# A change to a kernel

A Trainium2 kernel in Tile. Each change is traced through the code before it is run; then its result is given, and at the end why.

## The inputs

From the reference program:

~~~python
kernel_name = 'mk_cond_resid_d2_seqx_r8_4ef627'
~~~

The reference program's inputs, by name, type and shape:

~~~text
x: float32 [64, 32, 512]
itok_B_0_15: int32 [64]
itok_Bx16_0_63: int32 [64, 16]
itok_B_207_1644: int32 [64]
L0_cond_weights: float32 [16, 32, 32]
L1_cond_Wq: float32 [4096, 512]
L1_cond_Wk: float32 [1024, 512]
L1_cond_Wv: float32 [1024, 512]
L1_cond_Wo: float32 [512, 4096]
L1_cond_q_norm_w: float32 [128]
L1_cond_k_norm_w: float32 [128]
L1_cond_k_cache: float32 [64, 32, 8, 128]
L1_cond_v_cache: float32 [64, 32, 8, 128]
~~~

## The kernel

This version passes the check below. Parts that the changes do not touch are left out, as marked.

~~~python
import math
from contextlib import ExitStack
import numpy as np
import concourse.bass as bass
import concourse.tile as tile
from concourse import mybir
from concourse.masks import make_identity
from concourse._compat import with_exitstack
F32 = mybir.dt.float32
I32 = mybir.dt.int32
AF = mybir.ActivationFunctionType
ALU = mybir.AluOpType
AX = mybir.AxisListType
PSUM = bass.MemoryType.PSUM
DRAM = bass.MemoryType.DRAM
P = 128
B, S, HID = 64, 32, 512
D, HQ, HK = 128, 32, 8
REP = HQ // HK
PAGES, PSIZE, NPP = 64, 32, 16
L = NPP * PSIZE
LK = L + S
NCOND = 16
BT = P // S
NT = B // BT
NHH = 2
GH = HK // NHH
QH = GH * REP
KC = HID // P
VC = L // P
THETA = 10000.0
EPS = 1e-6
SCALE = 1.0 / math.sqrt(D)
NEG = -1e30
PSLOT = P // PSIZE
TWO_PI = 2.0 * math.pi
C1 = 6.28125
C2 = float((np.float32(TWO_PI - C1).view(np.uint32) & np.uint32(0xFFFFF000)).view(np.float32))
C3 = TWO_PI - C1 - C2
ROUND = 12582912.0
PI_IN = 3.1415925
ZROW = PAGES * PSIZE
DIRECT = BT + 2
PARTS = 4
WARM = 24
TRIG = 2
DEN_LOW, DEN_HIGH = 1e-15, 1e15
@with_exitstack
def cond_resid_paged_attention_kernel(
    ctx: ExitStack,
    tc: tile.TileContext,
    x: bass.AP,
    cond: bass.AP,
    lens: bass.AP,
    lens_row: bass.AP,
    pages: bass.AP,
# ... lines 57 to 68 left out
):
    nc = tc.nc
    HD = D // 2
    const = ctx.enter_context(tc.tile_pool(name="const", bufs=1))
    dram = ctx.enter_context(tc.tile_pool(name="dram", bufs=1, space=DRAM))
# ... lines 74 to 77 left out
    cond_sb = const.tile([P, NT], I32, tag="cond", name="cond_sb")
    nc.sync.dma_start(cond_sb, cond)
    lens_sb = const.tile([P, NT], I32, tag="lens", name="lens_sb")
    nc.scalar.dma_start(lens_sb, lens)
    freq = const.tile([P, HD], F32, tag="freq", name="freq")
    nc.scalar.dma_start(freq, inv_freq.partition_broadcast(P))
    norm_w = {}
    for name, src in (("q", qn_w), ("k", kn_w)):
        norm_w[name] = const.tile([P, D], F32, tag=f"norm_{name}", name=f"norm_{name}")
        nc.scalar.dma_start(norm_w[name], src.partition_broadcast(P))
    pages_sb = const.tile([B, NPP], I32, tag="pages", name="pages_sb")
    nc.scalar.dma_start(pages_sb, pages)
    lens_all_i = const.tile([P, B], I32, tag="lens_all_i", name="lens_all_i")
    nc.scalar.dma_start(lens_all_i, lens_row.partition_broadcast(P))
    part_i = const.tile([P, 1], I32, tag="part_i", name="part_i")
    nc.gpsimd.iota(part_i, pattern=[[0, 1]], base=0, channel_multiplier=1)
    ident = const.tile([P, P], F32, tag="ident", name="ident")
    make_identity(nc, ident)
    row_i = const.tile([P, 1], I32, tag="row_i", name="row_i")
    nc.vector.tensor_scalar(row_i, part_i, S - 1, None, ALU.bitwise_and)
    row = const.tile([P, 1], F32, tag="row", name="row")
    nc.vector.tensor_copy(row, row_i)
    cond_idx = const.tile([P, NT], I32, tag="cond_idx", name="cond_idx")
    nc.vector.tensor_scalar(cond_idx, cond_sb, float(S), row, ALU.mult, ALU.add)
    part = const.tile([P, 1], F32, tag="part", name="part")
    nc.vector.tensor_copy(part, part_i)
    v_idx = const.tile([P, B, VC], I32, tag="v_idx", name="v_idx")
    valid = const.tile([P, DIRECT, VC], F32, tag="valid", name="valid")
    v_row = const.tile([P, DIRECT * VC], I32, tag="v_row", name="v_row")
    pos = const.tile([P, NT], F32, tag="pos", name="pos")
    lens_all = const.tile([P, B], F32, tag="lens_all", name="lens_all")
    cos = const.tile([P, NT, HD], F32, tag="cos", name="cos")
    sin = const.tile([P, NT, HD], F32, tag="sin", name="sin")
    half_pi = const.tile([P, 1], F32, tag="half_pi", name="half_pi")
    minus_half = const.tile([P, GH], F32, tag="minus_half", name="minus_half")
    table_one = const.tile([P, ZROW // P * GH], F32, tag="table_one", name="table_one")
    rden = const.tile([P, NHH * NT * BT, GH], F32, tag="rden", name="rden")
    key_no = {}
    def positions():
        nc.vector.memset(half_pi, math.pi / 2)
        nc.vector.memset(minus_half, -0.5)
        nc.vector.tensor_copy(pos, lens_sb)
        nc.vector.tensor_scalar(pos, pos, row, None, ALU.add)
    def angles(t0, tmp):
        t1 = t0 + TRIG
        n = TRIG * HD
        ang, turns, red = (tmp[:, i, :] for i in range(3))
        nc.vector.tensor_tensor(
            ang.rearrange("p (t f) -> p t f", f=HD),
            freq.unsqueeze(1).to_broadcast([P, TRIG, HD]),
            pos[:, t0:t1].unsqueeze(2).to_broadcast([P, TRIG, HD]),
            ALU.mult,
        )
        nc.vector.tensor_scalar(turns, ang, 1.0 / TWO_PI, ROUND, ALU.mult, ALU.add)
        nc.vector.tensor_scalar(turns, turns, ROUND, None, ALU.subtract)
        nc.vector.scalar_tensor_tensor(red, turns, -C1, ang, ALU.mult, ALU.add)
        nc.vector.scalar_tensor_tensor(red, turns, -C2, red, ALU.mult, ALU.add)
        nc.vector.scalar_tensor_tensor(red, turns, -C3, red, ALU.mult, ALU.add)
        nc.vector.tensor_scalar(red, red, PI_IN, -PI_IN, ALU.min, ALU.max)
        nc.scalar.activation(sin[:, t0:t1, :].rearrange("p t f -> p (t f)"), red, AF.Sin)
        nc.scalar.activation(turns, red, AF.Abs)
        nc.scalar.activation(
            cos[:, t0:t1, :].rearrange("p t f -> p (t f)"),
            turns,
            AF.Sin,
            bias=half_pi,
            scale=-1.0,
        )
    def keys_there(to, n):
        for c in range(VC):
            nc.vector.tensor_scalar(to[:, :, c], lens_all[:, 0:n], key_no[c], None, ALU.is_gt)
    def cached_rows(pages_at):
        row2 = const.tile([P, 1], F32, tag="row2", name="row2")
        nc.vector.tensor_scalar(row2, row, float(NHH), None, ALU.mult)
        nc.vector.tensor_scalar(
            v_row,
            pages_at[:, 0 : DIRECT * VC],
            float(PSIZE * NHH),
            row2,
            ALU.mult,
            ALU.add,
        )
        nc.vector.tensor_copy(lens_all, lens_all_i)
        for c in range(VC):
            key_no[c] = const.tile([P, 1], F32, tag=f"key{c}", name=f"key{c}")
            nc.vector.tensor_scalar_add(key_no[c], part, float(c * P))
        keys_there(valid, DIRECT)
    def table_rows(pages_at, there, at):
        keys_there(there.rearrange("p (b c) -> p b c", c=VC), B)
        past = const.tile([P, 1], F32, tag="past", name="past")
        nc.vector.tensor_scalar_add(past, row, -float(ZROW))
        nc.vector.tensor_scalar(at, pages_at, float(PSIZE), past, ALU.mult, ALU.add)
        nc.vector.tensor_tensor(at, at, there, ALU.mult)
        nc.vector.tensor_scalar_add(
            v_idx.rearrange("p b c -> p (b c)"), at, float(ZROW)
        )
    x1t_d = [
        dram.tile([P, KC * P], F32, tag=f"x1t_d{t}", name=f"x1t_d{t}") for t in range(NT)
    ]
    v_tab = [
        dram.tile([ZROW + 1, GH * (D + 1)], F32, tag=f"v_tab{hh}", name=f"v_tab{hh}")
        for hh in range(NHH)
    ]
    acc_d = [dram.tile([P, HID], F32, tag=f"acc_d{t}", name=f"acc_d{t}") for t in range(NT)]
    def run(exact):
        with ExitStack() as pools:
            steps_of(exact, pools)
    def steps_of(exact, pools):
        def pool(name, bufs, **kw):
            return pools.enter_context(
                tc.tile_pool(name=f"{name}_{int(exact)}", bufs=bufs, **kw)
            )
        wpool = pool("weights", 1)
        kv = pool("kv", 1 if exact else 2)
        act = pool("act", 2)
        work = pool("work", 2)
# ... lines 194 to 203 left out
        uid = f"x{int(exact)}"
        v_bufs = [
            wpool.tile([P, VC, GH, D + 1], F32, tag=f"v{i}", name=f"v{i}_{uid}")
            for i in range(2)
        ]
        vn_bufs = [
            wpool.tile([P, GH, D + 1], F32, tag=f"vn{i}", name=f"vn{i}_{uid}")
            for i in range(2)
        ]
        last = {}
        wt = {}
        def load_w(kind, hh, g=0):
            if kind == "q":
                src = wq[:, (hh * QH + g * REP) * D : (hh * QH + (g + 1) * REP) * D]
            elif kind == "o":
                src = wo[(hh * QH + g * REP) * D : (hh * QH + (g + 1) * REP) * D, :]
            else:
                src = (wk if kind == "k" else wv)[:, hh * GH * D : (hh + 1) * GH * D]
            t = wpool.tile(
                [P, 4, 512], F32, tag=f"w{kind}{g}", name=f"w{kind}{g}_{hh}_{uid}"
            )
            wt[kind, hh, g] = t
            if kind == "o" and not exact:
                src = src.rearrange("(h j p) e -> h p j e", h=REP, p=S)
                for h in range(REP):
                    nc.sync.dma_start(t[h * S : (h + 1) * S, :, :], src[h])
                return
            nc.sync.dma_start(t, src.rearrange("(c p) e -> p c e", p=P))
        def load_cond_weights(t):
            w_sel = work.tile([P, S], F32, tag="w_sel", name=f"w_sel_{t}_{uid}")
            nc.gpsimd.indirect_dma_start(
                out=w_sel,
                out_offset=None,
                in_=w_cond,
                in_offset=bass.IndirectOffsetOnAxis(ap=cond_idx[:, t : t + 1], axis=0),
            )
            return w_sel
        def load_x(t):
            xt = work.tile([P, HID], F32, tag="acc", name=f"xt_{t}_{uid}", bufs=3)
            nc.sync.dma_start(xt, x[t * P : (t + 1) * P, :])
            return xt, load_cond_weights(t)
        last_k = []
        def load_k(hh, b):
            k_raw = kv.tile([P, NPP, GH, PSIZE], F32, tag="k_t", name=f"k_t_{hh}_{b}_{uid}")
            with ExitStack() as order:
                if exact and last_k:
                    order.enter_context(tc.issue_after(last_k[0]))
                _, page = nc.values_load_multi_w_load_instructions(
                    pages_sb[b : b + 1, :],
                    engines=[mybir.EngineType.SP],
                    min_val=0,
                    max_val=PAGES - 1,
                    skip_runtime_bounds_check_because="a block table names pages of the cache",
                )
            for j in range(NPP):
                ins = nc.sync.dma_start(
                    k_raw[:, j, :, :].rearrange("p g r -> p (g r)"),
                    kt[hh, bass.ds(page[j], 1)].rearrange("o d e -> (o d) e"),
                )
            last_k[:] = [ins.ins]
            return k_raw
        def mask_v(b, c, raw, eng=None):
            v_t, ok = v_bufs[b % 2], valid[:, b, c : c + 1]
            if eng is nc.scalar:
                nc.scalar.activation(v_t[:, c, :, 0:D], raw, AF.Copy, scale=ok)
            else:
                nc.vector.tensor_scalar(v_t[:, c, :, 0:D], raw, ok, None, ALU.mult)
            nc.vector.tensor_copy(v_t[:, c, :, D], ok.to_broadcast([P, GH]))
        def load_v(hh, b):
            v_t = v_bufs[b % 2]
            if not exact and not hh and b < DIRECT:
                if b < BT:
                    own = wpool.tile([P, VC, GH, D], F32, tag=f"wo{b}", name=f"raw_{b}")
                for c in range(VC):
                    if b < BT:
                        raw = own[:, c, :, :]
                    else:
                        raw = work.tile([P, GH, D], F32, tag="raw", name=f"raw_{b}_{c}")
                    nc.gpsimd.indirect_dma_start(
                        out=raw.rearrange("p g d -> p (g d)"),
                        out_offset=None,
                        in_=vc,
                        in_offset=bass.IndirectOffsetOnAxis(
                            ap=v_row[:, b * VC + c : b * VC + c + 1], axis=0
                        ),
                    )
                    if b >= BT:
                        mask_v(b, c, raw)
                return v_t if b >= BT else (v_t, own)
            for c in range(VC):
                nc.gpsimd.indirect_dma_start(
                    out=v_t[:, c, :, :].rearrange("p g d -> p (g d)"),
                    out_offset=None,
                    in_=v_tab[hh],
                    in_offset=bass.IndirectOffsetOnAxis(ap=v_idx[:, b, c : c + 1], axis=0),
                )
            return v_t
        def table_ones(hh):
            nc.sync.dma_start(
                v_tab[hh][0:ZROW, :].rearrange("(p k) (g e) -> p k g e", p=P, g=GH)[
                    :, :, :, D : D + 1
                ],
                table_one.rearrange("p (k g e) -> p k g e", g=GH, e=1),
            )
        def table_part(hh, i):
            rows = slice(i * ZROW // PARTS, (i + 1) * ZROW // PARTS)
            nc.sync.dma_start(
                v_tab[hh][rows, :].rearrange("n (g e) -> n g e", g=GH)[:, :, 0:D],
                vc.rearrange("(n h) (g d) -> h n g d", h=NHH, g=GH)[hh, rows],
            )
        def zero_row(hh):
            zeros = work.tile([1, GH * (D + 1)], F32, tag="raw", name=f"zeros{hh}")
            nc.vector.memset(zeros, 0.0)
            nc.sync.dma_start(v_tab[hh][ZROW : ZROW + 1, :], zeros)
        class Step:
            def __init__(self, n):
                self.n, self.hh, self.t = n, n // NT, n % NT
                self.name = f"{n}_{uid}"
                self.qt = {}
        def x1_a(st, mix=True):
            nonlocal x_next
            t = st.t
            if st.hh:
                st.acc = work.tile([P, HID], F32, tag="acc", name=f"acc_{st.name}", bufs=3)
                nc.sync.dma_start(st.acc, acc_d[t])
                st.x1t = work.tile([P, KC, P], F32, tag="x1t", name=f"x1t_{st.name}", bufs=1)
                nc.sync.dma_start(st.x1t.rearrange("p c q -> p (c q)"), x1t_d[t])
                return
            st.acc, w_sel = x_next
            st.bd = bd = work.tile([P, P], F32, tag="bd", name=f"bd_{st.name}")
            nc.gpsimd.memset(bd, 0.0)
            for i in range(BT):
                blk = slice(i * S, (i + 1) * S)
                nc.vector.tensor_copy(bd[blk, blk], w_sel[blk, :])
            if mix:
                x1_c(st)
            if t + 1 < NT and exact:
                x_next = load_x(t + 1)
        def x1_c(st):
            pm = ps_p.tile([P, 512], F32, tag="pp", name=f"pmix_{st.name}")
            nc.tensor.matmul(pm, st.bd, st.acc, start=True, stop=True)
            nc.vector.tensor_tensor(st.acc, pm, st.acc, ALU.add)
        def x1_b(st):
            if st.hh:
                return
            pm = ps_p.tile([P, KC, P], F32, tag="pp", name=f"px1t_{st.name}")
            for c in range(KC):
                nc.tensor.transpose(pm[:, c, :], st.acc[:, c * P : (c + 1) * P], ident)
            st.x1t = work.tile([P, KC, P], F32, tag="x1t", name=f"x1t_{st.name}", bufs=1)
            nc.scalar.copy(st.x1t, pm)
            nc.sync.dma_start(x1t_d[st.t], st.x1t.rearrange("p c q -> p (c q)"))
        def rot_tables(st):
            st.rot = {}
            c, s = cos[:, st.t, :], sin[:, st.t, :]
            for name, w in norm_w.items():
                cw = work.tile(
                    [P, 2, HD],
                    F32,
                    tag=f"cw_{name}",
                    name=f"cw_{name}_{st.name}",
                    bufs=1,
                )
                sw = work.tile(
                    [P, 2, HD],
                    F32,
                    tag=f"sw_{name}",
                    name=f"sw_{name}_{st.name}",
                    bufs=1,
                )
                w1, w2 = w[:, 0:HD], w[:, HD:D]
                nc.gpsimd.tensor_tensor(cw[:, 0, :], w1, c, ALU.mult)
                nc.gpsimd.tensor_tensor(cw[:, 1, :], w2, c, ALU.mult)
                nc.vector.scalar_tensor_tensor(
                    sw[:, 0, :], w2, -1.0, s, ALU.mult, ALU.mult
                )
                nc.gpsimd.tensor_tensor(sw[:, 1, :], w1, s, ALU.mult)
                st.rot[name] = cw, sw
        def project(st, w, name):
            pp = ps_p.tile([P, 512], F32, tag="pp", name=name)
            for c in range(KC):
                nc.tensor.matmul(
                    pp, st.x1t[:, c, :], w[:, c, :], start=(c == 0), stop=(c == KC - 1)
                )
            return pp
        def norm_rope(st, pp, name, kind):
            cw, sw = st.rot[kind]
            p4 = pp.rearrange("p (h e f) -> p h e f", h=4, e=2)
            sq = work.tile([P, 4, D], F32, tag="w2", name=f"sq_{name}", bufs=1)
            nc.scalar.activation(
                sq.rearrange("p h d -> p (h d)"), pp, AF.Square, scale=1.0 / math.sqrt(D)
            )
            ms = small.tile([P, 4], F32, tag="ms", name=f"ms_{name}")
            nc.vector.tensor_reduce(ms, sq, AX.X, ALU.add)
            nc.vector.tensor_scalar_add(ms, ms, EPS)
            rs = small.tile([P, 4], F32, tag="rs", name=f"rs_{name}")
            last["pool"] = nc.gpsimd.tensor_tensor(rs, ms, minus_half, ALU.pow).ins
            r = work.tile([P, 4, 2, HD], F32, tag="w1", name=f"rope_{name}")
            u = work.tile([P, 4, 2, HD], F32, tag="w2", name=f"ropeu_{name}", bufs=1)
            nc.vector.tensor_tensor(
                r.rearrange("p h e f -> p h (e f)"),
                pp.rearrange("p (h d) -> p h d", h=4),
                cw.rearrange("p e f -> p (e f)").unsqueeze(1).to_broadcast([P, 4, D]),
                ALU.mult,
            )
            for e in range(2):
# ... lines 409 to 420 left out
        def transposed(rd, name):
            pt = ps_p.tile([P, 4, P], F32, tag="pp", name=f"pt_{name}")
            for h in range(4):
                nc.tensor.transpose(pt[:, h, :], rd[:, h, :], ident)
            return pt
        def k_a(st):
            if st.n > 1 or exact:
                rot_tables(st)
            name = f"k_{st.name}"
            pp = project(st, wt["k", st.hh, 0], f"pp_{name}")
            st.k_rope = norm_rope(st, pp, name, "k")
        def k_b(st):
            pt = transposed(st.k_rope, f"k_{st.name}")
            st.kn = act.tile([P, GH, P], F32, tag="kn", name=f"kn_{st.name}")
            nc.scalar.copy(st.kn, pt)
        def v_a(st):
            pp = project(st, wt["v", st.hh, 0], f"pp_v_{st.name}")
            st.vn = vn_bufs[st.n % 2]
            nc.scalar.copy(st.vn[:, :, 0:D], pp.rearrange("p (g d) -> p g d", g=GH))
        def q_a(st, g):
            name = f"q_{st.name}_{g}"
            pp = project(st, wt["q", st.hh, g], f"pp_{name}")
            st.qt[g] = norm_rope(st, pp, name, "q")
        def q_b(st, g):
            pt = transposed(st.qt[g], f"q_{st.name}_{g}")
            qt = act.tile([P, BT, REP, S], F32, tag=f"qt{g}", name=f"qt_{st.name}_{g}")
            nc.scalar.copy(
                qt.rearrange("p b h s -> p h b s"),
                pt.rearrange("p h (b s) -> p h b s", b=BT),
            )
            st.qt[g] = qt
        def out_proj(st):
            po = ps_p.tile([P, HID], F32, tag="pp", name=f"pout_{st.name}")
            for i in range(QH):
                nc.tensor.matmul(
                    po,
                    st.ot[:, i, :],
                    wt["o", st.hh, i // 4][:, i % 4, :],
                    start=(i == 0),
                    stop=(i == QH - 1),
                )
            nc.vector.tensor_tensor(st.acc, po, st.acc, ALU.add)
            if exact or st is steps[-1]:
                store(st)
        def store(st):
            nc.sync.dma_start(
                out[st.t * P : (st.t + 1) * P, :] if st.hh else acc_d[st.t], st.acc
            )
        def new_ot(st):
            st.ot = act.tile([P, QH, P], F32, tag="ot", name=f"ot_{st.name}", bufs=1)
        class Batch:
            def __init__(self, st, bt):
                self.st, self.bt = st, bt
                self.n = st.n * BT + bt
                self.name = f"{st.name}_{bt}"
                self.b = st.t * BT + bt
                self.k_raw = load_k(st.hh, self.b)
                self.k, self.pr = {}, {}
            def load_values(self):
                self.v_t = load_v(self.st.hh, self.b)
                if isinstance(self.v_t, tuple):
                    self.v_t, raw = self.v_t
                    for c in range(VC):
                        mask_v(self.b, c, raw[:, c, :, :])
        def queries(ba, g):
            return ba.st.qt[g][:, ba.bt].rearrange("p h s -> p (h s)")
        def head_keys(ba, g, eng=None):
            k = work.tile([P, NPP, PSIZE], F32, tag="kh", name=f"kh_{ba.name}_{g}", bufs=4)
            if eng is nc.scalar:
                nc.scalar.copy(k, ba.k_raw[:, :, g, :])
            else:
                last["dve"] = nc.vector.tensor_copy(k, ba.k_raw[:, :, g, :]).ins
            ba.k[g] = k.rearrange("p j r -> p (j r)")
        def scores(ba, g):
            ps = ps_s.tile([P, VC, P], F32, tag="ps", name=f"ps_{ba.name}_{g}")
            for c in range(VC):
                nc.tensor.matmul(
                    ps[:, c, :],
                    ba.k[g][:, c * P : (c + 1) * P],
                    queries(ba, g),
                    start=True,
                    stop=True,
                )
            pr = work.tile([P, VC, P], F32, tag="pr", name=f"pr_{ba.name}_{g}", bufs=3)
            last["act"] = nc.scalar.activation(pr, ps, AF.Exp, scale=SCALE).ins
            ba.pr[g] = pr
        def new_scores(st):
            ps = ps_p.tile([P, GH, P], F32, tag="pp", name=f"psn_{st.name}")
# ... lines 509 to 518 left out
            st.pn = work.tile([P, GH, P], F32, tag="pn", name=f"pn_{st.name}", bufs=1)
            nc.scalar.activation(st.pn, ps, AF.Exp, scale=SCALE)
        def new_values(st, g0):
            if g0 == 0:
                st.nv = work.tile(
                    [P, BT, GH, D + 1], F32, tag="nv", name=f"nv_{st.name}", bufs=1
                )
            pv = [
                ps_p.tile([P, 2, D + 1], F32, tag="pp", name=f"pnv_{st.name}_{g0}_{bt}")
                for bt in range(BT)
            ]
            for i in range(2):
                for bt in range(BT):
                    own = slice(bt * S, (bt + 1) * S)
                    nc.tensor.matmul(
                        pv[bt][:, i, :],
                        st.pn[own, g0 + i, :],
                        st.vn[own, g0 + i, :],
                        start=True,
                        stop=True,
                    )
            for bt in range(BT):
                nc.scalar.copy(st.nv[:, bt, g0 : g0 + 2, :], pv[bt])
        def values(ba, g):
            if g % 2 == 0:
                ba.po = ps_o.tile([P, 2, D + 1], F32, tag="po", name=f"po_{ba.name}_{g}")
            for c in range(VC):
                nc.tensor.matmul(
                    ba.po[:, g % 2, :],
                    ba.pr[g][:, c, :],
                    ba.v_t[:, c, g, :],
                    start=(c == 0),
                    stop=(c == VC - 1),
                )
            if g == 0:
                ba.o = work.tile([P, GH, D], F32, tag="o", name=f"o_{ba.name}", bufs=1)
            if g % 2:
                both = slice(g - 1, g + 1)
                t = ba.st.nv[:, ba.bt, both, :]
                nc.vector.tensor_tensor(t, ba.po, t, ALU.add)
                rd = rden[:, ba.n, both]
                nc.vector.reciprocal(rd, t[:, :, D])
                nc.vector.tensor_tensor(
                    ba.o[:, both, :],
                    t[:, :, 0:D],
                    rd.unsqueeze(2).to_broadcast([P, 2, D]),
                    ALU.mult,
                )
        def turn(ba):
            nc.vector.transpose(
                ba.st.ot[:, :, ba.bt * S : (ba.bt + 1) * S],
                ba.o.rearrange("p g (j d) -> p (g j) d", d=S),
            )
        def exact_batch(ba, key_no):
            st, bt = ba.st, ba.bt
            ba.load_values()
            vn_b = kv.tile([S, GH, D + 1], F32, tag="vn_b", name=f"vn_b_{ba.name}")
            nc.gpsimd.dma_start(vn_b, st.vn[bt * S : (bt + 1) * S, :, :])
            mask = kv.tile([P, LK], F32, tag="mask", name=f"mask_{ba.name}")
            nc.vector.tensor_scalar(
                mask, key_no, lens_all[:, ba.b : ba.b + 1], NEG, ALU.is_ge, ALU.mult
            )
            for g in range(GH):
                name = f"{ba.name}_{g}"
                q = queries(ba, g)
                ps = ps_s.tile([P, LK], F32, tag="ps", name=f"ps_{name}")
                nc.tensor.matmul(
                    ps[:, 0:L], q, ba.k_raw[:, :, g, :], start=True, stop=True
                )
                nc.tensor.matmul(
                    ps[:, L:LK],
                    q,
                    st.kn[:, g, bt * S : (bt + 1) * S],
                    start=True,
                    stop=True,
                )
                p = work.tile([P, LK], F32, tag="sm", name=f"sm_{name}")
                nm = small.tile([P, 1], F32, tag="nm", name=f"nm_{name}")
                nc.vector.tensor_tensor_reduce(
                    p, ps, mask, -SCALE, 3.0e38, ALU.add, ALU.min, nm
                )
                den = small.tile([P, 1], F32, tag="den", name=f"den_{name}")
                nc.scalar.activation(p, p, AF.Exp, bias=nm, scale=-1.0, accum_out=den)
                rd = small.tile([P, 1], F32, tag="rd", name=f"rd_{name}")
                nc.vector.reciprocal(rd, den)
                nc.vector.tensor_scalar(p, p, rd, None, ALU.mult)
                pt = ps_t.tile([P, VC, P], F32, tag="pt", name=f"ppt_{name}")
                for c in range(VC):
                    nc.tensor.transpose(pt[:, c, :], p[:, c * P : (c + 1) * P], ident)
                po = ps_o.tile([P, 2, P], F32, tag="po", name=f"po_{name}")
                nc.tensor.transpose(po[0:S, 1, :], p[:, L:LK], ident)
                pts = work.tile([P, VC + 1, P], F32, tag="pts", name=f"pts_{name}")
                nc.scalar.copy(pts[:, 0:VC, :], pt)
                nc.scalar.copy(pts[0:S, VC, :], po[0:S, 1, :])
                o = po[:, 0, :]
                for c in range(VC):
                    nc.tensor.matmul(
                        o, ba.v_t[:, c, g, 0:D], pts[:, c, :], start=(c == 0), stop=False
                    )
                nc.tensor.matmul(
                    o, vn_b[:, g, 0:D], pts[0:S, VC, :], start=False, stop=True
                )
                nc.vector.tensor_copy(
                    st.ot[:, g * REP : (g + 1) * REP, bt * S : (bt + 1) * S],
                    o.rearrange("p (h s) -> p h s", h=REP),
                )
        steps = [Step(n) for n in range(NHH * NT)]
        x_next = load_x(0)
        if exact:
            nc.gpsimd.memset(vn_bufs[0], 0.0)
            nc.gpsimd.memset(vn_bufs[1], 0.0)
            key_no = wpool.tile([P, LK], F32, tag="key_no", name="key_no")
            key_no_i = work.tile([P, LK], I32, tag="sm", name="key_no_i")
            nc.gpsimd.iota(key_no_i, pattern=[[1, LK]], base=0, channel_multiplier=0)
            nc.vector.tensor_copy(key_no, key_no_i)
            nc.vector.memset(key_no[:, L:LK], -1e9)
            for st in steps:
                if st.t == 0:
                    load_w("k", st.hh)
                    load_w("v", st.hh)
                    for g in range(GH):
                        load_w("q", st.hh, g)
                        load_w("o", st.hh, g)
                x1_a(st)
                x1_b(st)
# ... lines 644 to 654 left out
        first, second = steps[0:2]
        load_w("q", 0, 0)
        load_w("k", 0)
        load_w("q", 0, 1)
        batch = Batch(first, 0)
        load_w("q", 0, 2)
        load_w("v", 0)
        load_w("q", 0, 3)
        x_second = load_x(1)
        later = Batch(first, 1)
        nc.gpsimd.memset(table_one, 1.0)
        table_ones(0)
        def keep_warm(n):
            warm = ps_p.tile([P, P], F32, tag="pp", name="warm")
            for _ in range(n):
                nc.tensor.matmul(warm, ident, ident, start=True, stop=True)
        keep_warm(WARM)
        pages_at = work.tile([P, B * VC], I32, tag="pr", name="pages_at", bufs=3)
        nc.scalar.dma_start(pages_at, pages_v)
        positions()
        trig = work.tile([P, 3, TRIG * HD], F32, tag="trig", name="trig0", bufs=1)
        angles(0, trig)
        x1_a(first, mix=False)
        x1_c(first)
        keep_warm(6)
# ... lines 680 to 682 left out
        cached_rows(pages_at)
        nc.vector.memset(vn_bufs[0][:, :, D : D + 1], 1.0)
        nc.vector.memset(vn_bufs[1][:, :, D : D + 1], 1.0)
        trig = work.tile([P, 3, TRIG * HD], F32, tag="trig", name="trig1", bufs=1)
        angles(TRIG, trig)
        batch.v_t, raw = load_v(0, 0)
        q_a(first, 0)
        k_a(first)
        for g in range(GH):
            head_keys(batch, g, nc.scalar)
        q_a(first, 1)
        q_b(first, 0)
        scores(batch, 0)
        for c in range(VC):
            mask_v(0, c, raw[:, c, :, :], nc.scalar)
        q_a(first, 2)
        k_b(first)
        x_next = x_second
        x1_a(second, mix=False)
        v_a(first)
        q_b(first, 1)
        scores(batch, 1)
        values(batch, 0)
        q_a(first, 3)
        rot_tables(second)
        q_b(first, 2)
        scores(batch, 2)
        head_keys(later, 0, nc.scalar)
        head_keys(later, 1, nc.scalar)
        x1_c(second)
        x1_b(second)
        rows_at = work.tile([P, 2, B * VC], F32, tag="w1", name="rows_at")
        table_rows(pages_at, rows_at[:, 0, :], rows_at[:, 1, :])
        later.load_values()
        v_a(second)
        q_b(first, 3)
        scores(batch, 3)
        new_scores(first)
        new_values(first, 0)
        values(batch, 1)
        new_values(first, 2)
        head_keys(later, 2)
        head_keys(later, 3)
        values(batch, 2)
        opening.close()
        def pieces(st):
# ... lines 729 to 737 left out
            }
            if st is second:
                do[6] = (k_b, (q_b, 0))
            return do
        valued, turned = (batch, GH - 1), batch
        new_ot(first)
        batch, later = later, Batch(first, 2)
        x_next = load_x(2)
        for st in steps:
            if st.n:
                new_ot(st)
            ahead = steps[st.n + 1] if st.n + 1 < len(steps) else None
            fill = pieces(ahead) if ahead else {}
            for bt in range(0 if st.n else 1, BT):
                this = batch
                for g in range(GH):
                    slot = bt * GH + g
                    scores(this, g)
                    if slot == 0:
                        new_scores(st)
                    if slot in (1, 2):
                        new_values(st, 2 * (slot - 1))
                    for piece in fill.get(slot, ()):
                        if isinstance(piece, tuple):
                            piece[0](ahead, piece[1])
                        else:
                            piece(ahead)
                    if slot == 3:
                        out_proj(steps[st.n - 1])
                        if st.n + 1 < NT // TRIG:
                            tmp = work.tile(
                                [P, 3, TRIG * HD], F32, tag="trig", name=f"trig_{st.n}", bufs=1
                            )
                            with tc.issue_after(last["dve"]), tc.issue_after(last["act"]):
                                angles((st.n + 1) * TRIG, tmp)
                    if slot == 5 and st.n:
                        store(steps[st.n - 1])
                    if slot == 6 and 0 < st.n and st.n + 2 < NT:
                        x_next = load_x(st.n + 2)
                    if st.n == 0 and slot in (4, 5, 6, 7):
                        table_part(0, slot - 4)
                    if st.n == 5 and slot == 5:
                        table_ones(1)
                    if 6 <= st.n < 10 and slot == 5:
                        table_part(1, st.n - 6)
                    if st.n in (0, 10) and slot == 8:
                        zero_row(st.n // 10)
                    if st.n in (0, NT) and slot in (12, 13, 14, 15):
                        load_w("o", st.hh, slot - 12)
                    if st.t == NT - 2 and st.hh + 1 < NHH:
                        if slot == 11:
                            load_w("k", st.hh + 1)
                            load_w("v", st.hh + 1)
                        if slot in (12, 13):
                            for i in range(2):
                                load_w("q", st.hh + 1, 2 * (slot - 12) + i)
                    if valued is not None:
                        values(*valued)
                    valued = this, g
                    if g == 1 and turned is not None:
                        turn(turned)
                    if later is not None:
                        head_keys(later, g)
                        if g == 2:
                            with tc.issue_after(last["pool"]):
                                later.load_values()
                turned = this
                batch, later = later, None
                n = st.n * BT + bt + 2
                if n < NHH * NT * BT:
                    later = Batch(steps[n // BT], n % BT)
        values(*valued)
        turn(turned)
        out_proj(steps[-1])
        rd = rden.rearrange("p n g -> p (n g)")
        good = work.tile([P, NHH * NT * BT * GH], F32, tag="w1", name="good")
        nc.vector.tensor_scalar(good, rd, DEN_LOW, None, ALU.is_ge)
        nc.vector.scalar_tensor_tensor(good, rd, DEN_HIGH, good, ALU.is_le, ALU.mult)
        count = small.tile([P, 1], F32, tag="ms", name="count")
        nc.vector.tensor_reduce(count, good, AX.X, ALU.add)
        ones = small.tile([P, 1], F32, tag="rs", name="ones")
        nc.vector.memset(ones, 1.0)
        pc = ps_p.tile([1, 1], F32, tag="pp", name="pcount")
# ... lines 821 to 824 left out
    redo = const.tile([1, 1], I32, tag="redo", name="redo")
# ... lines 826 to 856 left out
def kernel(**inputs):
# ... lines 858 to 861 left out
    for name, a in _laid_out({k: np.asarray(v) for k, v in inputs.items()}).items():
        arrays[f"in_{name}_dram"] = a
        args.append(
            nc.dram_tensor(
# ... lines 866 to 868 left out
    args.append(nc.dram_tensor("out_0_dram", (B * S, HID), F32, kind="ExternalOutput").ap())
# ... lines 870 to 874 left out
~~~

## The check

Each version is built for the chip and then run in the instruction-level simulator with its race detector on. The run must end, and the outputs must be finite and agree with the reference within bounds. A version can fail by a data race, a semaphore race, a deadlock, NaN or inf, wrong values, a read of memory that it has not written, or a refusal by the build. The simulator fills memory that was never written with NaN and refuses most reads of bytes that still belong to an earlier tile. Tile gives a tile its slot at its first write; tiles of one tag take their slots in the order in which the code first writes them, while other ready work may be reordered; a deadlock over slots is found when the kernel is built.

## Change 1, to the kernel above

~~~diff
--- before.py
+++ after.py
@@ -39,9 +39,7 @@
 C3 = TWO_PI - C1 - C2
 ROUND = 12582912.0
 PI_IN = 3.1415925
-ZROW = PAGES * PSIZE
-DIRECT = BT + 2
-PARTS = 4
+RAW = 3
 WARM = 24
 TRIG = 2
 DEN_LOW, DEN_HIGH = 1e-15, 1e15
@@ -87,8 +85,6 @@
         nc.scalar.dma_start(norm_w[name], src.partition_broadcast(P))
     pages_sb = const.tile([B, NPP], I32, tag="pages", name="pages_sb")
     nc.scalar.dma_start(pages_sb, pages)
-    lens_all_i = const.tile([P, B], I32, tag="lens_all_i", name="lens_all_i")
-    nc.scalar.dma_start(lens_all_i, lens_row.partition_broadcast(P))
     part_i = const.tile([P, 1], I32, tag="part_i", name="part_i")
     nc.gpsimd.iota(part_i, pattern=[[0, 1]], base=0, channel_multiplier=1)
     ident = const.tile([P, P], F32, tag="ident", name="ident")
@@ -101,18 +97,15 @@
     nc.vector.tensor_scalar(cond_idx, cond_sb, float(S), row, ALU.mult, ALU.add)
     part = const.tile([P, 1], F32, tag="part", name="part")
     nc.vector.tensor_copy(part, part_i)
-    v_idx = const.tile([P, B, VC], I32, tag="v_idx", name="v_idx")
-    valid = const.tile([P, DIRECT, VC], F32, tag="valid", name="valid")
-    v_row = const.tile([P, DIRECT * VC], I32, tag="v_row", name="v_row")
+    valid = const.tile([P, B, VC], F32, tag="valid", name="valid")
+    v_row = const.tile([P, B * VC], I32, tag="v_row", name="v_row")
     pos = const.tile([P, NT], F32, tag="pos", name="pos")
     lens_all = const.tile([P, B], F32, tag="lens_all", name="lens_all")
     cos = const.tile([P, NT, HD], F32, tag="cos", name="cos")
     sin = const.tile([P, NT, HD], F32, tag="sin", name="sin")
     half_pi = const.tile([P, 1], F32, tag="half_pi", name="half_pi")
     minus_half = const.tile([P, GH], F32, tag="minus_half", name="minus_half")
-    table_one = const.tile([P, ZROW // P * GH], F32, tag="table_one", name="table_one")
     rden = const.tile([P, NHH * NT * BT, GH], F32, tag="rden", name="rden")
-    key_no = {}
     def positions():
         nc.vector.memset(half_pi, math.pi / 2)
         nc.vector.memset(minus_half, -0.5)
@@ -143,40 +136,21 @@
             bias=half_pi,
             scale=-1.0,
         )
-    def keys_there(to, n):
-        for c in range(VC):
-            nc.vector.tensor_scalar(to[:, :, c], lens_all[:, 0:n], key_no[c], None, ALU.is_gt)
-    def cached_rows(pages_at):
+    def cached_rows(pages_at, lens_at):
         row2 = const.tile([P, 1], F32, tag="row2", name="row2")
         nc.vector.tensor_scalar(row2, row, float(NHH), None, ALU.mult)
         nc.vector.tensor_scalar(
-            v_row,
-            pages_at[:, 0 : DIRECT * VC],
-            float(PSIZE * NHH),
-            row2,
-            ALU.mult,
-            ALU.add,
+            v_row, pages_at, float(PSIZE * NHH), row2, ALU.mult, ALU.add
         )
-        nc.vector.tensor_copy(lens_all, lens_all_i)
+        nc.vector.tensor_copy(lens_all, lens_at)
         for c in range(VC):
-            key_no[c] = const.tile([P, 1], F32, tag=f"key{c}", name=f"key{c}")
-            nc.vector.tensor_scalar_add(key_no[c], part, float(c * P))
-        keys_there(valid, DIRECT)
-    def table_rows(pages_at, there, at):
-        keys_there(there.rearrange("p (b c) -> p b c", c=VC), B)
-        past = const.tile([P, 1], F32, tag="past", name="past")
-        nc.vector.tensor_scalar_add(past, row, -float(ZROW))
-        nc.vector.tensor_scalar(at, pages_at, float(PSIZE), past, ALU.mult, ALU.add)
-        nc.vector.tensor_tensor(at, at, there, ALU.mult)
-        nc.vector.tensor_scalar_add(
-            v_idx.rearrange("p b c -> p (b c)"), at, float(ZROW)
-        )
+            key = const.tile([P, 1], F32, tag=f"key{c}", name=f"key{c}")
+            nc.vector.tensor_scalar_add(key, part, float(c * P))
+            nc.vector.tensor_scalar(valid[:, :, c], lens_all, key, None, ALU.is_gt)
+    def other_half(by):
+        nc.gpsimd.tensor_scalar(v_row, v_row, by, None, ALU.add)
     x1t_d = [
         dram.tile([P, KC * P], F32, tag=f"x1t_d{t}", name=f"x1t_d{t}") for t in range(NT)
-    ]
-    v_tab = [
-        dram.tile([ZROW + 1, GH * (D + 1)], F32, tag=f"v_tab{hh}", name=f"v_tab{hh}")
-        for hh in range(NHH)
     ]
     acc_d = [dram.tile([P, HID], F32, tag=f"acc_d{t}", name=f"acc_d{t}") for t in range(NT)]
     def run(exact):
@@ -230,7 +204,7 @@
                 return
             nc.sync.dma_start(t, src.rearrange("(c p) e -> p c e", p=P))
         def load_cond_weights(t):
-            w_sel = work.tile([P, S], F32, tag="w_sel", name=f"w_sel_{t}_{uid}")
+            w_sel = work.tile([P, S], F32, tag="w_sel", name=f"w_sel_{t}_{uid}", bufs=1)
             nc.gpsimd.indirect_dma_start(
                 out=w_sel,
                 out_offset=None,
@@ -262,59 +236,24 @@
                 )
             last_k[:] = [ins.ins]
             return k_raw
-        def mask_v(b, c, raw, eng=None):
-            v_t, ok = v_bufs[b % 2], valid[:, b, c : c + 1]
-            if eng is nc.scalar:
-                nc.scalar.activation(v_t[:, c, :, 0:D], raw, AF.Copy, scale=ok)
-            else:
-                nc.vector.tensor_scalar(v_t[:, c, :, 0:D], raw, ok, None, ALU.mult)
-            nc.vector.tensor_copy(v_t[:, c, :, D], ok.to_broadcast([P, GH]))
-        def load_v(hh, b):
-            v_t = v_bufs[b % 2]
-            if not exact and not hh and b < DIRECT:
-                if b < BT:
-                    own = wpool.tile([P, VC, GH, D], F32, tag=f"wo{b}", name=f"raw_{b}")
-                for c in range(VC):
-                    if b < BT:
-                        raw = own[:, c, :, :]
-                    else:
-                        raw = work.tile([P, GH, D], F32, tag="raw", name=f"raw_{b}_{c}")
-                    nc.gpsimd.indirect_dma_start(
-                        out=raw.rearrange("p g d -> p (g d)"),
-                        out_offset=None,
-                        in_=vc,
-                        in_offset=bass.IndirectOffsetOnAxis(
-                            ap=v_row[:, b * VC + c : b * VC + c + 1], axis=0
-                        ),
-                    )
-                    if b >= BT:
-                        mask_v(b, c, raw)
-                return v_t if b >= BT else (v_t, own)
-            for c in range(VC):
-                nc.gpsimd.indirect_dma_start(
-                    out=v_t[:, c, :, :].rearrange("p g d -> p (g d)"),
-                    out_offset=None,
-                    in_=v_tab[hh],
-                    in_offset=bass.IndirectOffsetOnAxis(ap=v_idx[:, b, c : c + 1], axis=0),
-                )
-            return v_t
-        def table_ones(hh):
-            nc.sync.dma_start(
-                v_tab[hh][0:ZROW, :].rearrange("(p k) (g e) -> p k g e", p=P, g=GH)[
-                    :, :, :, D : D + 1
-                ],
-                table_one.rearrange("p (k g e) -> p k g e", g=GH, e=1),
-            )
-        def table_part(hh, i):
-            rows = slice(i * ZROW // PARTS, (i + 1) * ZROW // PARTS)
-            nc.sync.dma_start(
-                v_tab[hh][rows, :].rearrange("n (g e) -> n g e", g=GH)[:, :, 0:D],
-                vc.rearrange("(n h) (g d) -> h n g d", h=NHH, g=GH)[hh, rows],
-            )
-        def zero_row(hh):
-            zeros = work.tile([1, GH * (D + 1)], F32, tag="raw", name=f"zeros{hh}")
-            nc.vector.memset(zeros, 0.0)
-            nc.sync.dma_start(v_tab[hh][ZROW : ZROW + 1, :], zeros)
+        def fetch_v(b, c):
+            raw = work.tile([P, GH, D], F32, tag="raw", name=f"raw_{b}_{c}_{uid}", bufs=RAW)
+            nc.gpsimd.indirect_dma_start(
+                out=raw.rearrange("p g d -> p (g d)"),
+                out_offset=None,
+                in_=vc,
+                in_offset=bass.IndirectOffsetOnAxis(
+                    ap=v_row[:, b * VC + c : b * VC + c + 1], axis=0
+                ),
+            )
+            return raw
+        def mask_v(b, c, raw):
+            ok = valid[:, b, c : c + 1]
+            nc.scalar.activation(v_bufs[b % 2][:, c, :, 0:D], raw, AF.Copy, scale=ok)
+        def mask_ones(b):
+            nc.gpsimd.tensor_copy(
+                v_bufs[b % 2][:, :, :, D], valid[:, b, :].unsqueeze(2).to_broadcast([P, VC, GH])
+            )
         class Step:
             def __init__(self, n):
                 self.n, self.hh, self.t = n, n // NT, n % NT
@@ -330,7 +269,7 @@
                 nc.sync.dma_start(st.x1t.rearrange("p c q -> p (c q)"), x1t_d[t])
                 return
             st.acc, w_sel = x_next
-            st.bd = bd = work.tile([P, P], F32, tag="bd", name=f"bd_{st.name}")
+            st.bd = bd = work.tile([P, P], F32, tag="bd", name=f"bd_{st.name}", bufs=1)
             nc.gpsimd.memset(bd, 0.0)
             for i in range(BT):
                 blk = slice(i * S, (i + 1) * S)
@@ -396,7 +335,7 @@
             nc.vector.tensor_reduce(ms, sq, AX.X, ALU.add)
             nc.vector.tensor_scalar_add(ms, ms, EPS)
             rs = small.tile([P, 4], F32, tag="rs", name=f"rs_{name}")
-            last["pool"] = nc.gpsimd.tensor_tensor(rs, ms, minus_half, ALU.pow).ins
+            nc.gpsimd.tensor_tensor(rs, ms, minus_half, ALU.pow)
             r = work.tile([P, 4, 2, HD], F32, tag="w1", name=f"rope_{name}")
             u = work.tile([P, 4, 2, HD], F32, tag="w2", name=f"ropeu_{name}", bufs=1)
             nc.vector.tensor_tensor(
@@ -475,13 +414,18 @@
                 self.name = f"{st.name}_{bt}"
                 self.b = st.t * BT + bt
                 self.k_raw = load_k(st.hh, self.b)
-                self.k, self.pr = {}, {}
-            def load_values(self):
-                self.v_t = load_v(self.st.hh, self.b)
-                if isinstance(self.v_t, tuple):
-                    self.v_t, raw = self.v_t
-                    for c in range(VC):
-                        mask_v(self.b, c, raw[:, c, :, :])
+                self.k, self.pr, self.raw = {}, {}, {}
+                self.v_t = v_bufs[self.b % 2]
+            def fetch(self, c):
+                self.raw[c] = fetch_v(self.b, c)
+            def fill(self, c):
+                mask_v(self.b, c, self.raw[c])
+            def values_of_all(self):
+                for c in range(VC):
+                    self.fetch(c)
+                for c in range(VC):
+                    self.fill(c)
+                mask_ones(self.b)
         def queries(ba, g):
             return ba.st.qt[g][:, ba.bt].rearrange("p h s -> p (h s)")
         def head_keys(ba, g, eng=None):
@@ -571,7 +515,7 @@
             )
         def exact_batch(ba, key_no):
             st, bt = ba.st, ba.bt
-            ba.load_values()
+            ba.values_of_all()
             vn_b = kv.tile([S, GH, D + 1], F32, tag="vn_b", name=f"vn_b_{ba.name}")
             nc.gpsimd.dma_start(vn_b, st.vn[bt * S : (bt + 1) * S, :, :])
             mask = kv.tile([P, LK], F32, tag="mask", name=f"mask_{ba.name}")
@@ -634,6 +578,7 @@
             nc.vector.memset(key_no[:, L:LK], -1e9)
             for st in steps:
                 if st.t == 0:
+                    other_half(1.0 if st.hh else -1.0)
                     load_w("k", st.hh)
                     load_w("v", st.hh)
                     for g in range(GH):
@@ -662,8 +607,6 @@
         load_w("q", 0, 3)
         x_second = load_x(1)
         later = Batch(first, 1)
-        nc.gpsimd.memset(table_one, 1.0)
-        table_ones(0)
         def keep_warm(n):
             warm = ps_p.tile([P, P], F32, tag="pp", name="warm")
             for _ in range(n):
@@ -671,8 +614,10 @@
         keep_warm(WARM)
         pages_at = work.tile([P, B * VC], I32, tag="pr", name="pages_at", bufs=3)
         nc.scalar.dma_start(pages_at, pages_v)
+        lens_at = work.tile([P, B], I32, tag="pr", name="lens_at", bufs=3)
+        nc.scalar.dma_start(lens_at, lens_row.partition_broadcast(P))
         positions()
-        trig = work.tile([P, 3, TRIG * HD], F32, tag="trig", name="trig0", bufs=1)
+        trig = work.tile([P, 3, TRIG * HD], F32, tag="raw", name="trig0", bufs=RAW)
         angles(0, trig)
         x1_a(first, mix=False)
         x1_c(first)
@@ -680,12 +625,13 @@
         x1_b(first)
         keep_warm(4)
         rot_tables(first)
-        cached_rows(pages_at)
+        cached_rows(pages_at, lens_at)
         nc.vector.memset(vn_bufs[0][:, :, D : D + 1], 1.0)
         nc.vector.memset(vn_bufs[1][:, :, D : D + 1], 1.0)
-        trig = work.tile([P, 3, TRIG * HD], F32, tag="trig", name="trig1", bufs=1)
+        trig = work.tile([P, 3, TRIG * HD], F32, tag="raw", name="trig1", bufs=RAW)
         angles(TRIG, trig)
-        batch.v_t, raw = load_v(0, 0)
+        for c in range(RAW):
+            batch.fetch(c)
         q_a(first, 0)
         k_a(first)
         for g in range(GH):
@@ -693,8 +639,11 @@
         q_a(first, 1)
         q_b(first, 0)
         scores(batch, 0)
-        for c in range(VC):
-            mask_v(0, c, raw[:, c, :, :], nc.scalar)
+        batch.fill(0)
+        batch.fetch(3)
+        batch.fill(1)
+        batch.fill(2)
+        mask_ones(batch.b)
         q_a(first, 2)
         k_b(first)
         x_next = x_second
@@ -702,6 +651,9 @@
         v_a(first)
         q_b(first, 1)
         scores(batch, 1)
+        batch.fill(3)
+        for c in range(RAW):
+            later.fetch(c)
         values(batch, 0)
         q_a(first, 3)
         rot_tables(second)
@@ -711,9 +663,6 @@
         head_keys(later, 1, nc.scalar)
         x1_c(second)
         x1_b(second)
-        rows_at = work.tile([P, 2, B * VC], F32, tag="w1", name="rows_at")
-        table_rows(pages_at, rows_at[:, 0, :], rows_at[:, 1, :])
-        later.load_values()
         v_a(second)
         q_b(first, 3)
         scores(batch, 3)
@@ -721,6 +670,11 @@
         new_values(first, 0)
         values(batch, 1)
         new_values(first, 2)
+        later.fill(0)
+        later.fetch(3)
+        for c in range(1, VC):
+            later.fill(c)
+        mask_ones(later.b)
         head_keys(later, 2)
         head_keys(later, 3)
         values(batch, 2)
@@ -742,6 +696,8 @@
         valued, turned = (batch, GH - 1), batch
         new_ot(first)
         batch, later = later, Batch(first, 2)
+        for c in range(RAW):
+            later.fetch(c)
         x_next = load_x(2)
         for st in steps:
             if st.n:
@@ -766,7 +722,7 @@
                         out_proj(steps[st.n - 1])
                         if st.n + 1 < NT // TRIG:
                             tmp = work.tile(
-                                [P, 3, TRIG * HD], F32, tag="trig", name=f"trig_{st.n}", bufs=1
+                                [P, 3, TRIG * HD], F32, tag="raw", name=f"trig_{st.n}", bufs=RAW
                             )
                             with tc.issue_after(last["dve"]), tc.issue_after(last["act"]):
                                 angles((st.n + 1) * TRIG, tmp)
@@ -774,16 +730,8 @@
                         store(steps[st.n - 1])
                     if slot == 6 and 0 < st.n and st.n + 2 < NT:
                         x_next = load_x(st.n + 2)
-                    if st.n == 0 and slot in (4, 5, 6, 7):
-                        table_part(0, slot - 4)
-                    if st.n == 5 and slot == 5:
-                        table_ones(1)
-                    if 6 <= st.n < 10 and slot == 5:
-                        table_part(1, st.n - 6)
-                    if st.n in (0, 10) and slot == 8:
-                        zero_row(st.n // 10)
-                    if st.n in (0, NT) and slot in (12, 13, 14, 15):
-                        load_w("o", st.hh, slot - 12)
+                    if st.n == 0 and 5 <= slot < 9 or st.n == NT and slot >= 12:
+                        load_w("o", st.hh, (slot - 5 if st.n == 0 else slot - 12))
                     if st.t == NT - 2 and st.hh + 1 < NHH:
                         if slot == 11:
                             load_w("k", st.hh + 1)
@@ -799,13 +747,20 @@
                     if later is not None:
                         head_keys(later, g)
                         if g == 2:
-                            with tc.issue_after(last["pool"]):
-                                later.load_values()
+                            later.fill(0)
+                            later.fetch(3)
+                            for c in range(1, VC):
+                                later.fill(c)
+                            mask_ones(later.b)
                 turned = this
                 batch, later = later, None
                 n = st.n * BT + bt + 2
                 if n < NHH * NT * BT:
                     later = Batch(steps[n // BT], n % BT)
+                    if n == NT * BT:
+                        other_half(1.0)
+                    for c in range(RAW):
+                        later.fetch(c)
         values(*valued)
         turn(turned)
         out_proj(steps[-1])
~~~

### Trace

1. The diff, hunk by hunk.
 - Constants: `ZROW`, `DIRECT`, `PARTS` go; `RAW = 3` comes.
 - Const pool: `lens_all_i`, `v_idx`, `table_one`, the `key_no` dict go; `valid` becomes [P,64,4], `v_row` [P,256].
 - `cached_rows(pages_at, lens_at)` fills `v_row`, `lens_all`, `valid` for all batches; `table_rows` and `v_tab` go; `other_half` adds to `v_row` on GpSimd.
 - `w_sel` and `bd` drop to `bufs=1`.
 - `load_v` and the table helpers become `fetch_v` (tag "raw", 3 slots), `mask_v` (ScalarE), `mask_ones` (GpSimd).
 - `Batch` gets `fetch`, `fill`, `values_of_all`; `last["pool"]` goes.
 - Exact path: `values_of_all`, and `other_half` at `st.t == 0`.
 - Opening: `lens_at` in tag "pr", `trig` tiles in tag "raw", fetches and fills interleaved.
 - Loop: `load_w("o")` at slots 5..8 of step 0, fill at `g == 2`, fetch of three pieces at batch end, `other_half(1.0)` at n = 64.

2. Row numbers. `v_row = pages_at*64 + row2`, with row2 = 2*(p & 31). The removed table copy read `vc` as "(n h) (g d)", so row 2*(page*32+r)+hh is the wanted one. For half 0 this is exact; half 1 needs +1. The maximum is 63*64+62+1 = 4095, inside the 4096 rows that the former rearrange implies. The values lie below 2^24, so fp32 arithmetic on integers is exact. In bounds.

3. When does `v_row` change? n = st.n*4+bt+2 = 64 at st.n = 15, bt = 2. By then `batch` is number 63. Its `fetch(3)` was written at `g == 2` of that same bt, and `fetch(0..2)` one batch earlier. So all half-0 gathers precede `other_half(1.0)` in code, and the gathers of batch 64 follow it. The in-place write must wait for those DMAs and the later gathers for it; all touch `v_row`, a tile, so Tile places both waits. The Trainium skill warns that consecutive Pool instructions are no barrier between cores; here the consumer is a DMA issued from the Pool queue, and Tile's tracked read-after-write covers it.

4. Exact path: `v_row` enters with +1. At hh = 0 it gets -1.0, giving the base; at hh = 1, +1.0. Each `st.t == 0` occurs once per half, so 0 then 1 is right. `valid` and `lens_all` were filled by the fast run, before the redo.

5. Can the raw slots deadlock? First writes in code order: trig0, trig1, b0 raw0, raw1, raw2, raw3, b1 raw0, raw1, raw2, raw3. raw0 takes slot 3; raw1 waits for trig0's readers, raw2 for trig1's. raw3 waits for `batch.fill(0)`, which stands before `fetch(3)`. b1 raw0..2 wait for fills 1, 2 and 3, all written earlier. b1 raw3 waits for `later.fill(0)`. Every wait points backward.
 Middle trip, st.n = 1, bt = 0: three fetches of batch 5 are outstanding; at g = 2 come fill(0), fetch(3), fills 1..3; slot 3 then makes `trig_1`, which needs raw1 free, already filled in code. Its `issue_after` edges name `head_keys` of g = 2 and the Exp of g = 3, neither of which depends on a raw tile. The next fetches need raw2, raw3 and trig. st.n = 0 starts at slot 4, so slot 3 is absent there.
 Last: n ≥ 128 makes `later` None, and the `later is not None` guard skips fill.

6. `values_of_all` writes fetch 0..3 and only then fill 0..3. Does fetch(3) block for ever? It needs raw0's slot, freed by fill(0), which is later in code but on ScalarE, dependent on fetch(0), `valid` and the matmuls of an earlier batch that read the same value buffer. It is ready work of another tile, so it may go ahead of the blocked gather. No cycle forms.

7. `w_sel` with one slot: `load_x(1)` is written before `x1_a(first)` reads `w_sel` 0. The second gather waits for those VectorE copies, which wait for `nc.gpsimd.memset(bd, 0.0)`, written later on the same engine. Is Pool stuck behind the gather? A tile without a slot is not yet issued, while the memset on `bd` is ready and may be reordered ahead. The copies then run and the slot frees. In the loop, `load_x(st.n + 2)` follows the use of the previous `x_next`; the positions inside `pieces` are left out. `bd` of the next step waits only for the previous `x1_c` matmul, earlier in code for the printed steps.

8. Value buffers. Batch b uses `v_bufs[b % 2]`. At bt = 1 of step 0, `later` is batch 2 (buffer 0); the last read, `values(batch0, 3)`, is at slot 4, g = 0, ahead of the fill at g = 2. `mask_v` writes columns 0:D and `mask_ones` column D, disjoint, both before `values` in code. For batch 0, fill(3) and `mask_ones` precede `values(batch, 0)`. `mask_ones` touches only SBUF, so GpSimd is legal. `valid` holds lens > c*128+p, giving zero weight and zero denominator share for absent keys, as the DVE mask did.

9. "pr" tag: `pages_at` and `lens_at` hold two of three slots until `cached_rows`, which does not depend on scores; the first `pr` takes the third. `lens_at` has its DMA before its read. Weights: `wo0..3` are loaded at slots 5..8 with index 0..3, ahead of `out_proj(steps[0])` in step 1, slot 3; the half-1 loads at slots 12..15 follow `out_proj(steps[15])` at slot 3 of step 16. No former raw tile contends for those tags now.

10. Space, fast run, bytes per partition with 32-byte rounding. Const 15,040; weights 16,512+4,160+81,920 = 102,592; kv 16,384; act 28,672; work 6,144 acc, 128, 6,144 raw, 2,048 x1t, 512 bd, 2,048 cw/sw, 2,048 w2, 4,096 w1, 8,192 kh, 6,144 pr, 2,048 pn, 8,256 nv, 2,048 o = 49,856. Sum 212,544. The Trainium skill gives about 208 KiB usable, leaving about 300 for the `small` pool, whose `ms` and `rs` take 64 per buffer. Growth against the passing version: const +1,856-1,024-512-32 = +288; work +2,048-1,536-128-512 = -128; net +160. The printed total fits, narrowly; left-out const or `small` lines are unknown. The exact run gains 6,144 of raw, but lacks kh, pr, nv and the second `k_t`, and sums near 194,000.

11. Removed names: `last["pool"]`, `v_idx`, `v_tab`, `key_no[c]` have no printed reader left; the exact `key_no` is its own tile.

12. Weighing. No printed line gives a cycle, stale read or wrong row. The riskiest new access is the in-place `other_half` on `v_row` beside gathers reading it; its place after batch 63's `fetch(3)` plus Tile's tracking closes it. The residual risk is the tight space sum. The forecast is a pass.

Verdict before the run: it passes the check (chance of passing: 83 in 100).

### Result

The version deadlocked.

~~~text
DeadlockException: Deadlock detected!
Tile w_sel_1_x0_231 (needed by I-234, InstDMACopy from kernel.py::208) is waiting for a slot of tag 'w_sel' of pool 'work_0' (bufs=1); all of that tag's slots are held by w_sel_0_x0_163.
If the tiles on a line above must be live at the same time, raise bufs= for their tag or give some of them another tag.
  line 825, in kernel: with tile.TileContext(nc) as tc:
~~~

## Trying a fix

The message says that the gather I-234, at line 208, needs a slot for `w_sel_1`, while `w_sel_0` holds the only one. The change set this off with `bufs=1` on `w_sel`. `x_second = load_x(1)` writes that gather before `x1_a(first, mix=False)`, whose copies are the last readers of `w_sel_0`. Those copies need `nc.gpsimd.memset(bd, 0.0)`, also on Pool and also written later. Step 7 saw this chain but counted on the memset overtaking the gather; the run refutes that. The second gather can instead follow the memset and the copies in code. Moving the call does this without spending 128 bytes on a second slot. `values_of_all` has the same slip: `fetch(3)` precedes `fill(0)`, which frees its slot among three. It is mended too.

~~~diff
--- before.py
+++ after.py
@@ -422,7 +422,9 @@
                 mask_v(self.b, c, self.raw[c])
             def values_of_all(self):
-                for c in range(VC):
+                for c in range(RAW):
                     self.fetch(c)
-                for c in range(VC):
+                self.fill(0)
+                self.fetch(RAW)
+                for c in range(1, VC):
                     self.fill(c)
                 mask_ones(self.b)
@@ -606,5 +608,4 @@
         load_w("v", 0)
         load_w("q", 0, 3)
-        x_second = load_x(1)
         later = Batch(first, 1)
         def keep_warm(n):
@@ -621,4 +622,5 @@
         angles(0, trig)
         x1_a(first, mix=False)
+        x_second = load_x(1)
         x1_c(first)
         keep_warm(6)
~~~

Every printed `w_sel` gather now follows the copies that free its slot: `load_x(2)` already stood after `x1_a(second, mix=False)`, and the exact path loads after its copies. `x_second` is still set before its use. The raw tiles follow the same rule, fetch 3 after fill 0. No bytes are added, so the narrow sum of 212,544 stands. What remains is a later slot wait in left-out lines, or the unknown size of `small`; a pass is likelier than not. Chance of passing: 77 in 100.

The patched version passed the check.

The run confirms that the patch cures the deadlock; it was not run on a chip. It gives up the early place of `x_second`'s load; moving `load_cond_weights(1)` alone would keep it. "Every printed `w_sel` gather" is too wide: in the loop the copies come from `pieces`, which is left out. The `values_of_all` hunk is unproven, and "the same slip" overstates it: `fill(0)` runs on ScalarE.

## Why change 1 failed

A tile that finds its tag full waits until a held tile is released, and release needs that tile's readers. The first half comes from the message, the order of those readers from the code. The memset's part in the ring stays inferred, since the message does not name it. Before the change `w_sel` took two slots from `work`, so both tiles could be live and the early load needed no release.

On a chip. The build stops while the instructions are being ordered, so no program exists and nothing reaches a chip.

The trace in hindsight. Step 7 reached the exact place and closed it with "the memset on `bd` is ready and may be reordered ahead". The step took it that the scheduler would lift later GpSimd work over a gather blocked on a slot, but the opening stands under `tc.manual_schedule()`, in lines left out of the print, which keeps each engine's written order. The printed order showed the danger: one slot, two live tiles.

Step 6 leaned on the same idea for `fetch(3)` and `fill(0)`. No run contradicts its conclusion: the release there is on ScalarE, not on the engine of the blocked gather. The patched version changes that order as well, so its pass does not decide the point. Step 12 ranked `other_half` and space above this, and its "No printed line gives a cycle" passed over `bufs=1` with the early `load_x(1)`, which is printed.

Step 10 has a slip: the old "raw" tag was sized by `zeros`, [1, 516] F32, 2,064 bytes padded to 2,080. So "raw" grew by 1,984, work changed by -192 and the net is +96, not +160. The total of 212,544 is unaffected.

To carry over. When a change lowers `bufs` for a tag, or adds a tile to it, list in code order each tile's first write and last read; if the next first write comes before the readers of the tile it must displace, check whether those readers, or any work they need, can be held up behind the blocked write: later on its own engine where the written order is fixed, as here by `tc.manual_schedule()`, or waiting for its result or for a slot that it holds up. Do not close that ring on the scheduler's freedom to reorder where `tc.manual_schedule` fixes the engine's order.
